# A change to a kernel

A Trainium2 kernel in raw Bass. Each change is traced through the code before it is run; then its result is given, and at the end why.

## The inputs

From the reference program:

~~~python
kernel_name = 'mk_conv_attn_hybrid_d2_conv_nhwc128_r4_d35eea'
~~~

The reference program's inputs, by name, type and shape:

~~~text
x: float32 [16, 32, 32, 32]
L0_conv_bias: float32 [1, 32, 1, 1]
L0_conv_up_filter: float32 [1, 1, 12, 12]
L0_conv_dn_filter: float32 [1, 1, 12, 12]
L1_attn_Wq: float32 [32, 32]
L1_attn_Wk: float32 [32, 32]
L1_attn_Wv: float32 [32, 32]
L1_ffn_gate_w: float32 [16, 32]
L1_ffn_gate_b: float32 [16]
L1_ffn_weight1: float32 [16, 33, 128]
L1_ffn_weight2: float32 [16, 129, 32]
~~~

## The kernel

This version passes the check below. Parts that the changes do not touch are left out, as marked.

~~~python
from contextlib import ExitStack
import numpy as np
import concourse.bass as bass
from concourse import mybir
F32 = mybir.dt.float32
F16 = mybir.dt.float16
BF16 = mybir.dt.bfloat16
ALU = mybir.AluOpType
ACT = mybir.ActivationFunctionType
X = mybir.AxisListType.X
B, H, W, C = 16, 32, 32, 32
S = H * W
P = 128
R = P // C
JW = W // R
BC = H * JW
GB = 4
G = B // GB
KT = S // P
HB = KT // R
TAPS = 12
NS = 7
SPAN = NS + R - 1
AROWS = 2 * NS + 1
TROW = 128
UP_AT, DN_AT = 58, 57
EW = 2 * W + 1
E_ = 16
HID = 128
GE = GB * E_
TOP = 8
SLOT = 1024
BANK = 512
NEG = -1.0e30
SLOPE, GAIN = 0.2, float(np.sqrt(2.0))
EPS = 1e-5
PACK = [[8], [7, 1], [6, 2], [5, 3], [4]]
NU = len(PACK)
def packed(u):
    at, out = 0, []
    for n in PACK[u]:
        out.append((n, at))
        at += n * P
    return out
UCOLS = [sum(p) * P for p in PACK]
UOFF = [sum(UCOLS[:u]) for u in range(NU)]
PCOLS = sum(UCOLS)
PLACE = {KT - n: UOFF[u] + at for u in range(NU) for n, at in packed(u)}
C_ID, C_Q, C_QREP, C_MASK, C_AVG, C_BD, C_BDE, C_HALF, C_SUM, C_COLS = 0, 128, 256, 384, 512, 640, 644, 648, 650, 652
def constants():
# ... lines 51 to 57 left out
    t[:C, C_QREP:C_QREP + P] = np.tile(q, (1, R))
    t[:, C_MASK:C_MASK + P] = np.triu(np.full((P, P), NEG), 1)
    t[:, C_AVG:C_AVG + P] = np.tile(np.eye(C), (R, R)) / R
# ... lines 61 to 63 left out
    t[C - 1::C, C_SUM:C_SUM + 2] = np.kron(np.eye(2), np.ones((2, 1)))
    return t
def schedule():
    ev = [("xT", 0), ("small", 0), ("gn_mean", 0), ("small", 1), ("gn_var", 0), ("small", 2), ("xT", 1), ("normalise", 0),
          ("xT", 2), ("xT", 3), ("dnT", 0), ("gn_mean", 1), ("gn_var", 1), ("normalise", 1)]
    for t in range(-7, B + 6):
        def on(n):
            return 0 <= n < B
        def put(batch, *e):
            if on(batch):
                ev.append(e)
        g5, g6, g7, g8 = ((t - k) // GB if (t - k) % GB == 0 and on(t - k) else None for k in (5, 6, 7, 8))
        if g5 is not None:
            ev += [("proj", g5, 0), ("proj", g5, 1), ("mean", g5)]
        put(t + 1, "score", t + 1, 0)
        put(t, "shift", t)
        if g5 is not None:
            ev.append(("dev", g5))
        if g7 is not None:
            ev += [("logit_exp", g7)]
        put(t + 7, "up", t + 7)
        put(t, "prob", t, 0)
        if g6 is not None:
            ev += [("uT", g6)]
        if g7 is not None:
            ev += [("route", g7)]
        put(t + 1, "score", t + 1, 1)
        put(t, "prob", t, 1)
        put(t, "low", t, 0)
        if g6 is not None:
            ev += [("logits", g6)]
        put(t + 7, "leak", t + 7)
        put(t - 1, "pv", t - 1)
        put(t + 1, "score", t + 1, 2)
        put(t, "prob", t, 2)
        put(t, "low", t, 1)
        if g6 is not None:
            ev += [("logit_max", g6)]
        if g8 is not None:
            ev += [("wT", g8)]
        put(t + 2, "zK", t + 2)
        put(t + 6, "down", t + 6)
        put(t + 1, "score", t + 1, 3)
        put(t, "prob", t, 3)
        put(t, "low", t, 2)
        put(t + 2, "yQ", t + 2)
        if g8 is not None:
            ev += [("pool", g8)]
        put(t + 1, "score", t + 1, 4)
        put(t, "prob", t, 4)
        put(t, "low", t, 3)
        put(t + 2, "zV", t + 2)
        if (t + 3) % GB == 0 and on(t + 3):
            g = (t + 3) // GB
            ev += [("tok", g), ("centred", g)]
        put(t + 1, "minus_max", t + 1)
        put(t, "low", t, 4)
        if (t + 3) % GB == 0 and on(t + 3):
            ev += [("split_z", g)]
            if g + 2 < G:
                ev += [("gn_mean", g + 2), ("gn_var", g + 2), ("normalise", g + 2)]
    ev += [("hidden", 0), ("experts", 0), ("turned", 0)] + [("scatter", g) for g in range(G)]
    return ev
EVENTS = schedule()
ON_A = ("xT", "small", "dnT", "gn_mean", "gn_var", "proj", "score", "uT", "shift", "down", "wT", "pool", "centred", "yQ",
        "experts", "turned", "scatter")
ON_B = ("up", "prob", "logits", "pv", "tok", "zK", "zV", "hidden")
A = {e: n for n, e in enumerate(e for e in EVENTS if e[0] in ON_A)}
BU = {e: n for n, e in enumerate(e for e in EVENTS if e[0] in ON_B)}
def hybrid_kernel(nc, x, bias, up_filter, dn_filter, Wq, Wk, Wv, gate_w, gate_b, weight1, weight2, out):
    def by_token(v):
        return v.rearrange("b h w c -> b (h w) c").rearrange("(g b) (a p r) c -> g p b a (r c)", g=G, a=2, r=R)
    x_tokens, out_tokens = by_token(x), by_token(out)
    cst_dram = nc.inline_tensor(constants(), name="shape_constants").ap()
    tables = nc.dram_tensor("filter_tables", (2, AROWS, TROW), F32, kind="Internal").ap()
    with ExitStack() as ctx:
        def sb(name, shape, dt=F32):
            return ctx.enter_context(nc.sbuf_tensor(name, shape, dt))
        def sem(name):
            return ctx.enter_context(nc.semaphore(name))
        cst = sb("cst", [P, C_COLS])
        ident = cst[:, C_ID:C_ID + P]
        ident_b = sb("ident_b", [P, P], BF16)
        mask_b = sb("mask_b", [P, P], BF16)
        ident_h = sb("ident_h", [P, P], F16)
# ... lines 149 to 160 left out
        UU = sb("UU", [P, SPAN, 2, 2 * W])
        D = sb("D", [P, NS, C])
        DD = sb("DD", [P, SPAN, R, C])
        y = sb("y", [P, 2, R, BC])
        tF = sb("tF", [P, SLOT])
        sq_z = sb("sq_z", [P, SLOT])
        zss = sb("zss", [P, 32])
        zrstd = sb("zrstd", [P, 32])
        z32 = sb("z32", [P, 32, C])
        z4 = sb("z4", [P, 32, 4, C], F16)
        zK = sb("zK", [P, 3, S], F16)
        yQ = sb("yQ", [P, 3, S], F16)
        zV = sb("zV", [P, 3, KT, 2 * C], F16)
        negmax = sb("negmax", [P, 2, KT])
        M4 = sb("M4", [P, KT, 4, C], F16)
        e32 = sb("e32", [P, 2, SLOT])
        Pp = sb("Pp", [P, 2, 2, PCOLS], F16)
        oT = sb("oT", [P, 2, S])
        t2_all = sb("t2_all", [P, G, SLOT])
        uT = sb("uT", [P, S])
# ... lines 181 to 193 left out
        wT = sb("wT", [P, KT, GE])
# ... lines 195 to 206 left out
        BB = sb("BB", [P, 4, C], F16)
# ... lines 208 to 213 left out
        def early_part(rows, at, n, a):
            return early[0:rows, at:at + a * n].rearrange("p (a t) -> p a t", a=a)
        upE = early_part(P, 0, EW, AROWS)
        upD = early_part(P, 1024, 2 * W, AROWS)
        dnE = early_part(C, 2048, 2 * W, AROWS)
        U = early[:, 3072:3072 + NS * P].rearrange("p (m q t) -> p m q t", m=NS, q=2)
# ... lines 220 to 223 left out
        psA = ctx.enter_context(nc.psum_tensor("psA", [P, 2, SLOT], F32))
        psB = ctx.enter_context(nc.psum_tensor("psB", [P, 2, SLOT], F32))
        def slot(e):
            return psA[:, A[e] % 2, :] if e in A else psB[:, BU[e] % 2, :]
# ... lines 228 to 232 left out
        dn_reversed = sem("dn_reversed")
        tables_stored = sem("tables_stored")
        toeplitz_loaded = sem("toeplitz_loaded")
        pads_zero = sem("pads_zero")
        fills_ready = sem("fills_ready")
        power_ready = sem("power_ready")
        masks_ready = sem("masks_ready")
        a_filled, a_drained = sem("a_filled"), sem("a_drained")
        b_filled, b_drained = sem("b_filled"), sem("b_drained")
        U_ready = sem("U_ready")
        UU_ready = sem("UU_ready")
# ... lines 244 to 248 left out
        y_ready = sem("y_ready")
        z_squared = sem("z_squared")
        z_var, z_rstd = sem("z_var"), sem("z_rstd")
        z_split = sem("z_split")
        z4_ready = sem("z4_ready")
        y_high = sem("y_high")
        max_ready = sem("max_ready")
        low_ready = sem("low_ready")
        t2_mean = sem("t2_mean")
        t2_centred = sem("t2_centred")
        t2_squared = sem("t2_squared")
# ... lines 260 to 265 left out
        result = sem("result")
        stored = sem("stored")
        dve_chain = sem("dve_chain")
        block = ctx.enter_context(nc.Block())
        @block.sync
        def _(sp):
            sp.dma_start(x_all[:, 0, :].rearrange("p (b a n) -> p b a n", b=GB, a=2), x_tokens[0]).then_inc(x_loaded[0], 16)
            sp.dma_start(cst[:, :], cst_dram).then_inc(cst_loaded, 16)
            sp.dma_start(wq_sb[:, :], Wq).then_inc(proj_loaded, 16)
            sp.dma_start(wk_sb[:, :], Wk).then_inc(proj_loaded, 16)
            sp.dma_start(wv_sb[:, :], Wv).then_inc(proj_loaded, 16)
            for b in range(GB):
                sp.dma_start(gw_sb[:, b, :], gate_w).then_inc(proj_loaded, 16)
            for g in range(1, G):
                sp.dma_start(x_all[:, g, :].rearrange("p (b a n) -> p b a n", b=GB, a=2), x_tokens[g]).then_inc(x_loaded[g], 16)
            for b in range(GB):
                sp.dma_start(gb_sb[E_ * b:E_ * b + E_, :], gate_b.rearrange("(e a) -> e a", a=1)).then_inc(proj_loaded, 16)
            sp.wait_ge(a_filled, A["down", B - 1] + 1)
            sp.dma_start(w1_sb, weight1.rearrange("e d h -> d e h")).then_inc(ffn_loaded, 16)
            sp.dma_start(w2_sb, weight2[:, 0:HID, :].rearrange("e h o -> h e o")).then_inc(ffn_loaded, 16)
            sp.dma_start(w2b_sb, weight2[:, HID:HID + 1, :].rearrange("e h o -> h e o")).then_inc(ffn_loaded, 16)
            for g in range(G):
                sp.wait_ge(result, g + 1)
                sp.dma_start(out_tokens[g], x_all[:, g, :].rearrange("p (b a n) -> p b a n", b=GB, a=2)).then_inc(stored, 16)
            sp.wait_ge(stored, 16 * G)
        @block.gpsimd
        def _(pool):
            nc.gpsimd.memset(pads[:, :, :], 0.0).then_inc(pads_zero, 1)
            nc.gpsimd.memset(dnrow[:, :], 0.0).then_inc(pads_zero, 1)
            nc.gpsimd.memset(power[:, :], -0.5).then_inc(power_ready, 1)
            nc.gpsimd.memset(UU[:, :, :, :], 0.0).then_inc(fills_ready, 1)
            nc.gpsimd.memset(DD[:, :, :, :], 0.0).then_inc(fills_ready, 1)
            nc.gpsimd.memset(z32[:, :, :], 1.0).then_inc(fills_ready, 1)
            nc.gpsimd.memset(M4[:, :, :, :], 0.0).then_inc(fills_ready, 1)
            nc.gpsimd.memset(pooled[:, :, :], 1.0).then_inc(fills_ready, 1)
            nc.gpsimd.memset(ones[:, :], 1.0).then_inc(fills_ready, 1)
            pool.wait_ge(power_ready, 1)
            def inverse_root(v, n):
                return nc.gpsimd.tensor_tensor(v, v, power[:, 0:1].broadcast_to([P, n]), ALU.pow)
            def image_input(g):
                pool.wait_ge(xn_ready, g + 1)
                if g == 0:
                    pool.wait_ge(filters_loaded, 48)
                if g >= 2:
                    pool.wait_ge(b_filled, BU["up", GB * (g - 1) - 1] + 1)
                nc.gpsimd.tensor_tensor(xin[:, g % 2, :].rearrange("p (b h j) -> p b h j", b=GB, h=H),
                                        x_all[:, g, :].rearrange("p (b h j) -> p b h j", b=GB, h=H),
                                        biasr[:, :].unsqueeze(1).unsqueeze(3).broadcast_to([P, GB, H, JW]),
                                        ALU.add).then_inc(xin_ready, 1)
            for e in EVENTS:
                name, g = e[0], e[1]
                if name == "gn_var":
                    pool.wait_ge(a_drained, A["gn_var", g] + 1)
                    inverse_root(grstd[:, g, :], GB).then_inc(g_rstd, 1)
                elif name == "normalise":
                    image_input(g)
                elif name == "centred":
                    pool.wait_ge(z_var, g + 1)
                    inverse_root(zrstd[:, :], 32).then_inc(z_rstd, 1)
                elif name == "split_z":
                    pool.wait_ge(z_split, g + 1)
                    nc.gpsimd.tensor_copy(z4[:, :, 2:4, :], z4[:, :, 0:2, :]).then_inc(z4_ready, 1)
                elif name == "mean":
                    pool.wait_ge(t2_mean, g + 1)
                    if g >= 1:
                        pool.wait_ge(a_filled, A["pool", g - 1] + 1)
                    nc.gpsimd.tensor_tensor(u[:, :, :].rearrange("p k (b c) -> p b k c", b=GB),
                                            t2_all[:, g, :].rearrange("p (b k c) -> p b k c", b=GB, k=KT),
                                            nmean[:, :].rearrange("p (b k) -> p b k", b=GB).unsqueeze(3).broadcast_to([P, GB, KT, C]),
                                            ALU.add).then_inc(t2_centred, 1)
                elif name == "dev":
                    v = u[:, :, :].rearrange("p k (b c) -> p (k b) c", c=C)
                    pool.wait_ge(t2_var, g + 1)
                    inverse_root(urstd[:, :], 32).then_inc(t2_rstd, 1)
                    pool.wait_ge(t2_rstd, g + 1)
                    nc.gpsimd.tensor_tensor(v, v, urstd[:, :].unsqueeze(2).broadcast_to([P, 32, C]), ALU.mult).then_inc(u_ready, 1)
        @block.scalar
        def _(act):
# ... lines 344 to 349 left out
            act.dma_start(tables.rearrange("f a t -> a f t"), pads[0:AROWS, :, :]).then_inc(tables_stored, 16)
            act.wait_ge(tables_stored, 16)
            up_src = bass.AP(tensor=tables.tensor, offset=0, ap=[[2, C], [TROW, AROWS], [1, EW]])
            dn_src = bass.AP(tensor=tables.tensor, offset=AROWS * TROW, ap=[[2, C], [TROW, AROWS], [1, 2 * W]])
            for b in range(R):
                act.dma_start(upE[C * b:C * b + C, :, :], up_src).then_inc(toeplitz_loaded, 16)
            act.dma_start(dnE[:, :, :], dn_src).then_inc(toeplitz_loaded, 16)
            for e in EVENTS:
                name, n = e[0], e[1]
                if e in BU:
                    act.wait_ge(b_filled, BU[e] + 1)
                if name == "up":
                    if n >= 2:
                        act.wait_ge(a_filled, A["down", n - 2] + 1)
                    nc.scalar.activation(y[:, n % 2, :, :].rearrange("p t n -> p (t n)"), slot(e), ACT.Copy).then_inc(b_drained, 1)
                elif name == "tok":
                    nc.scalar.activation(t2_all[:, n, :], slot(e), ACT.Copy).then_inc(b_drained, 1)
                elif name == "centred":
                    act.wait_ge(a_filled, A[e] + 1)
                    if n >= 1:
                        act.wait_ge(z_var, n)
                    nc.scalar.activation(sq_z[:, :], slot(e), ACT.Square).then_inc(z_squared, 1)
                elif name == "zK":
                    src = slot(e).bitcast(F16)[:, 0:S].rearrange("p (a r q) -> p a r q", a=2, r=R)
                    nc.scalar.activation(zK[:, n % 3, :].rearrange("p (a q r) -> p a r q", a=2, r=R), src,
                                         ACT.Copy).then_inc(b_drained, 1)
                elif name == "zV":
                    nc.scalar.activation(zV[:, n % 3, :, :].rearrange("p k d -> p (k d)"), slot(e).bitcast(F16)[:, 0:KT * 2 * C],
                                         ACT.Copy).then_inc(b_drained, 1)
                elif name == "yQ":
                    act.wait_ge(a_filled, A[e] + 1)
                    nc.scalar.activation(yQ[:, n % 3, :], slot(e), ACT.Copy).then_inc(y_high, 1)
                elif name == "prob":
                    m = NU * n + e[2]
                    if m >= 2:
                        act.wait_ge(low_ready, m - 1)
                    N = UCOLS[e[2]]
                    nc.scalar.activation(e32[:, m % 2, 0:N], slot(e)[:, 0:N], ACT.Exp)
                    nc.scalar.activation(Pp[:, n % 2, 0, UOFF[e[2]]:UOFF[e[2]] + N], slot(e)[:, 0:N], ACT.Exp).then_inc(b_drained, 1)
                elif name == "pv":
                    nc.scalar.activation(oT[64 * (n % 2):64 * (n % 2) + 64, n // 2 % 2, :], slot(e)[0:64, :],
                                         ACT.Copy).then_inc(b_drained, 1)
                elif name == "mean":
                    act.wait_ge(t2_centred, n + 1)
# ... lines 394 to 404 left out
        def _(dve):
            chained = [0]
            def link(ins):
                chained[0] += 1
                ins.then_inc(dve_chain, 1)
                dve.wait_ge(dve_chain, chained[0])
            def blocks(n, m, like, first=C_BD):
                return cst[0:like, first:first + n].unsqueeze(2).broadcast_to([like, n, m])
            dve.wait_ge(filters_loaded, 48)
            nc.vector.tensor_copy(pads[:, 1, DN_AT:DN_AT + TAPS], dnrow[:, ::-1]).then_inc(dn_reversed, 1)
            dve.wait_ge(cst_loaded, 16)
            nc.vector.tensor_copy(ident_b[:, :], ident).then_inc(masks_ready, 1)
            nc.vector.tensor_copy(mask_b[:, :], cst[:, C_MASK:C_MASK + P]).then_inc(masks_ready, 1)
            nc.vector.tensor_copy(ident_h[:, :], ident).then_inc(masks_ready, 1)
            for e in EVENTS:
                name, n = e[0], e[1]
                if e in A and name not in ("centred", "yQ"):
                    dve.wait_ge(a_filled, A[e] + 1)
                s = slot(e) if e in A else None
                if name == "xT":
                    nc.vector.tensor_copy(xF_all[:, n, :], s).then_inc(a_drained, 1)
                    dve.wait_ge(a_drained, A[e] + 1)
                    for b in range(GB):
                        link(nc.vector.bn_stats(stats[:, :], xF_all[:, n, BC * b:BC * b + BC]))
# ... lines 429 to 439 left out
                elif name == "normalise":
# ... lines 441 to 443 left out
                        ins = nc.vector.tensor_scalar(x_all[:, n, r], xF_all[:, n, r], gmean[:, n, b:b + 1], grstd[:, n, b:b + 1],
                                                      ALU.subtract, ALU.mult)
                    ins.then_inc(xn_ready, 1)
                    if n == 0:
                        dve.wait_ge(toeplitz_loaded, 16 * 5)
                        link(nc.vector.tensor_tensor(upD, upE[:, :, 0:2 * W], upE[:, :, 1:2 * W + 1], ALU.add))
                        nc.vector.tensor_tensor(U[:, :, 0, :], upD[:, 1:2 * NS:2, :], upD[:, 2:2 * NS + 1:2, :], ALU.add).then_inc(U_ready, 1)
                        nc.vector.tensor_tensor(U[:, :, 1, :], upD[:, 0:2 * NS - 1:2, :], upD[:, 1:2 * NS:2, :], ALU.add).then_inc(U_ready, 1)
                        dve.wait_ge(U_ready, 2)
                        dve.wait_ge(fills_ready, 6)
                        for r in range(R):
                            q = slice(C * r, C * r + C)
                            nc.vector.tensor_copy(UU[q, R - 1 - r:R - 1 - r + NS, :, :], U[q, :, :, :]).then_inc(UU_ready, 1)
                elif name == "small" and n == 0:
                    link(nc.vector.tensor_copy(wvT[:, :], s[0:C, 0:C]))
                    link(nc.vector.tensor_copy(A_sb[:, :], s[0:C, P:P + C]))
                    nc.vector.tensor_tensor(gateT[:, :, :], s[:, BANK:BANK + E_].unsqueeze(1).broadcast_to([P, GB, E_]),
                                            blocks(GB, E_, P), ALU.mult).then_inc(a_drained, 1)
                elif name == "small" and n == 1:
                    link(nc.vector.tensor_copy(T1[:, :, :], s[0:C, 0:C].unsqueeze(1).broadcast_to([C, R, C])))
# ... lines 464 to 473 left out
                    for r in range(R):
                        ins = nc.vector.tensor_copy(DD[:, r:r + NS, r, :], D[:, :, :])
                    ins.then_inc(a_drained, 1)
                elif name == "leak":
                    v = y[:, n % 2, :, :].rearrange("p t n -> p (t n)")
                    dve.wait_ge(b_drained, BU["up", n] + 1)
                    nc.vector.scalar_tensor_tensor(out=v, in0=v, scalar=SLOPE, in1=v, op0=ALU.mult, op1=ALU.max).then_inc(y_ready, 1)
                elif name == "down":
                    b = n % GB
                    nc.vector.scalar_tensor_tensor(out=tF[:, BC * b:BC * b + BC], in0=s[:, 0:BC], scalar=GAIN,
                                                   in1=xF_all[:, n // GB, BC * b:BC * b + BC], op0=ALU.mult, op1=ALU.add).then_inc(a_drained, 1)
                elif name == "centred":
                    dve.wait_ge(z_squared, n + 1)
                    link(nc.vector.tensor_reduce(zss[:, :], sq_z[:, :].rearrange("p (n c) -> p n c", c=C), X, ALU.add))
                    nc.vector.tensor_scalar(zrstd[:, :], zss[:, :], 1.0 / C, EPS, ALU.mult, ALU.add).then_inc(z_var, 1)
                elif name == "split_z":
                    s = slot(("centred", n)).rearrange("p (n c) -> p n c", c=C)
                    dve.wait_ge(z_rstd, n + 1)
                    if n >= 1:
                        dve.wait_ge(b_filled, BU["zK", GB * n - 1] + 1)
                    nc.vector.tensor_tensor(z32[:, :, 0:C - 1], s[:, :, 0:C - 1],
                                            zrstd[:, :].unsqueeze(2).broadcast_to([P, 32, C - 1]), ALU.mult).then_inc(a_drained, 1)
                    dve.wait_ge(a_drained, A["centred", n] + 1)
                    link(nc.vector.tensor_copy(z4[:, :, 0, :], z32[:, :, :]))
                    nc.vector.tensor_tensor(z4[:, :, 1, :], z32[:, :, :], z4[:, :, 0, :], ALU.subtract).then_inc(z_split, 1)
                elif name == "yQ":
                    dve.wait_ge(y_high, n + 1)
                    v = yQ[2 * C:P, n % 3, :]
                    nc.vector.tensor_tensor(v, s[2 * C:P, :], v, ALU.subtract).then_inc(a_drained, 1)
                elif name == "score":
                    for k, (m, at) in enumerate(packed(e[2])):
                        ins = nc.vector.tensor_reduce(negmax[:, n % 2, m - 1:m], s[:, at:at + P * m], X, ALU.max, negate=True)
                    ins.then_inc(a_drained, 1)
                elif name == "minus_max":
                    dve.wait_ge(a_drained, A["score", n, NU - 1] + 1)
                    v = negmax[:, n % 2, :].unsqueeze(2).broadcast_to([P, KT, 2])
                    link(nc.vector.tensor_copy(M4[:, :, 0:2, C - 1], v))
                    nc.vector.tensor_tensor(M4[:, :, 2:4, C - 1], v, M4[:, :, 0:2, C - 1], ALU.subtract).then_inc(max_ready, 1)
                elif name == "shift":
                    v = yQ[:, n % 3, :]
                    nc.vector.tensor_tensor(v, v, s.bitcast(F16)[:, 0:S], ALU.add).then_inc(a_drained, 1)
                elif name == "low":
                    m, N, o = NU * n + e[2], UCOLS[e[2]], UOFF[e[2]]
                    dve.wait_ge(b_drained, BU["prob", n, e[2]] + 1)
                    nc.vector.tensor_tensor(Pp[:, n % 2, 1, o:o + N], e32[:, m % 2, 0:N], Pp[:, n % 2, 0, o:o + N],
                                            ALU.subtract).then_inc(low_ready, 1)
                elif name == "proj":
                    sv = s.rearrange("p (k d) -> p k d", k=KT)
                    av = att[:, :].rearrange("p (b k c) -> p k b c", b=GB, k=KT)[:, :, 2 * e[2]:2 * e[2] + 2, :]
                    link(nc.vector.reciprocal(rsum[:, e[2], :, :], sv[:, :, 2 * C:2 * C + 2]))
                    nc.vector.tensor_tensor(av, sv[:, :, 0:2 * C].rearrange("p k (b c) -> p k b c", b=2),
                                            rsum[:, e[2], :, :].unsqueeze(3).broadcast_to([P, KT, 2, C]), ALU.mult).then_inc(a_drained, 1)
                elif name == "mean":
                    dve.wait_ge(a_drained, A["proj", n, 1] + 1)
                    dve.wait_ge(b_drained, BU["tok", n] + 1)
                    link(nc.vector.tensor_tensor(t2_all[:, n, :], t2_all[:, n, :], att[:, :], ALU.add))
                    link(nc.vector.tensor_reduce(nmean[:, :], t2_all[:, n, :].rearrange("p (n c) -> p n c", c=C), X, ALU.add))
                    nc.vector.tensor_scalar(nmean[:, :], nmean[:, :], -1.0 / C, None, ALU.mult).then_inc(t2_mean, 1)
                elif name == "dev":
                    dve.wait_ge(t2_squared, n + 1)
                    link(nc.vector.tensor_reduce(uss[:, :], sq_u[:, :].rearrange("p (n c) -> p n c", c=C), X, ALU.add))
                    nc.vector.tensor_scalar(urstd[:, :], uss[:, :], 1.0 / C, EPS, ALU.mult, ALU.add).then_inc(t2_var, 1)
# ... lines 536 to 567 left out
        def _(pe):
            def by_tile(v):
                w = v.rearrange("p (a q r) -> p a r q", a=2, r=R)
                return lambda k: w[:, k // R, k % R, :]
            def turn(s, src, idn, n=P):
                for k in range(KT):
                    ins = nc.tensor.transpose(s[:, n * k:n * k + n], src(k), idn)
                return ins
            def within(v, shift):
                return v.rearrange("p (h j) -> p h j", j=JW)[:, :, max(0, shift):JW + min(0, shift)]
            def convolve(out_cols, matrices):
                for i, (m, v, shift) in enumerate(sorted(matrices, key=lambda a: a[2] != 0)):
                    ins = nc.tensor.matmul(within(out_cols, -shift), m, within(v, shift), start=i == 0, stop=i == len(matrices) - 1)
                return ins
            def pieces(first, last):
                cuts = [first] + [c for c in (BANK,) if first < c < last] + [last]
                return list(zip(cuts, cuts[1:]))
            pe.wait_ge(cst_loaded, 16)
            for e in EVENTS:
# ... lines 587 to 613 left out
                elif name == "small":
                    pe.wait_ge(a_drained, A["small", 1] + 1)
                    ins = nc.tensor.matmul(s[:, 0:C], T1[:, :, :], cst[0:C, C_Q:C_Q + C], start=True, stop=True)
                elif name == "dnT":
                    pe.wait_ge(toeplitz_loaded, 16 * 5)
                    rows = dnE.rearrange("p a t -> p (a t)")
                    for m in range(NS):
                        ins = nc.tensor.matmul(s[:, C * m:C * m + C], rows[:, 2 * W * (2 * m + 1):2 * W * (2 * m + 3)], ident[0:C, 0:C],
# ... lines 622 to 631 left out
                elif name == "down":
                    pe.wait_ge(y_ready, n + 1)
                    if n == 0:
                        pe.wait_ge(a_drained, A["dnT", 0] + 1)
                    ins = convolve(s[:, 0:BC], [(DD[:, R * k + t + 3, :, :], y[:, n % 2, t, :], k) for k in (-1, 0, 1)
                                                for t in range(R) if 0 <= R * k + t + 3 < SPAN])
                elif name == "tok":
                    pe.wait_ge(a_drained, A["down", GB * n + GB - 1] + 1)
                    ins = turn(s, lambda k: tF[:, P * k:P * k + P], ident)
                elif name == "centred":
                    for k in range(KT):
                        ins = nc.tensor.matmul(s[:, P * k:P * k + P], tF[:, P * k:P * k + P], cst[:, C_Q:C_Q + P], start=True, stop=True)
                elif name == "zK":
                    pe.wait_ge(z4_ready, n // GB + 1)
                    if n == 0:
                        pe.wait_ge(masks_ready, 3)
                    ins = turn(s.bitcast(F16), lambda k: z4[:, KT * (n % GB) + k, :, :], ident_h[:, :])
                elif name == "zV":
                    ins = turn(s.bitcast(F16), lambda k: zK[0:2 * C, n % 3, P * k:P * k + P], ident_h[0:2 * C, 0:2 * C], 2 * C)
                elif name == "yQ":
                    pe.wait_ge(b_drained, BU["zK", n] + 1)
                    if n == 0:
                        pe.wait_ge(a_drained, A["small", 2] + 1)
# ... lines 655 to 678 left out
                            if diagonal:
                                ins = nc.tensor.matmul(s[:, lo:lo + P], mask_b[:, :], ident_b[:, :], start=False, stop=True)
                elif name == "pv":
                    pe.wait_ge(low_ready, NU * (n + 1))
                    pe.wait_ge(b_drained, BU["zV", n] + 1)
                    for i in range(2):
                        last = R * (i + 1) - 1
                        for j in range(last + 1):
                            q = max(P * j, BANK * i)
                            N = BANK * (i + 1) - q
# ... lines 689 to 734 left out
_INS = ['x', 'L0_conv_bias', 'L0_conv_up_filter', 'L0_conv_dn_filter', 'L1_attn_Wq', 'L1_attn_Wk', 'L1_attn_Wv',
        'L1_ffn_gate_w', 'L1_ffn_gate_b', 'L1_ffn_weight1', 'L1_ffn_weight2']
_OUTS = [((16, 32, 32, 32), 'float32')]
def kernel(**inputs):
# ... lines 739 to 744 left out
    for name in _INS:
        a = _np.ascontiguousarray(inputs[name])
        arrays[f"in_{name}_dram"] = a
        args.append(nc.dram_tensor(f"in_{name}_dram", a.shape, _mybir.dt.from_np(a.dtype), kind="ExternalInput").ap())
    for i, (shape, dtype) in enumerate(_OUTS):
        dt = _mybir.dt.from_np(_np.dtype(dtype))
        args.append(nc.dram_tensor(f"out_{i}_dram", shape, dt, kind="ExternalOutput").ap())
# ... lines 752 to 755 left out
~~~

## The check

Each version is built for the chip and then run in the instruction-level simulator with its race detector on. The run must end, and the outputs must be finite and agree with the reference within bounds. A version can fail by a data race, a semaphore race, a deadlock, NaN or inf, wrong values, a read of memory that it has not written, or a refusal by the build. The simulator fills memory that was never written with NaN and refuses most reads of bytes that still belong to an earlier tile. The race detector takes semaphore waits and drains, with what follows from them, as order. Queue order serves between TensorE's matmuls and transposes, except in the row-tile case below; on another engine it does not order a compute instruction's write after an earlier compute instruction's read, whatever the distance. It also counts as data races, when nothing orders them, two engines on one PSUM bank and 32-partition quadrant, reads included; two matmuls from different row tiles of one tiling mode into one bank and quadrant; and two Pool instructions in which different Q7 cores both read or both write the same 16 partitions, the cores being counted from each operand's start partition. A wait on an engine's compute instruction covers its earlier compute instructions. Most reads of SBUF or PSUM bytes last written under another tensor's name are refused, padding included.

## Change 1, to the kernel above

~~~diff
--- before.py
+++ after.py
@@ -29,6 +29,7 @@
 HID = 128
 GE = GB * E_
 TOP = 8
+POOL_LOW = (1, 3)
 SLOT = 1024
 BANK = 512
 NEG = -1.0e30
@@ -64,9 +65,9 @@
     t[C - 1::C, C_SUM:C_SUM + 2] = np.kron(np.eye(2), np.ones((2, 1)))
     return t
 def schedule():
-    ev = [("xT", 0), ("small", 0), ("gn_mean", 0), ("small", 1), ("gn_var", 0), ("small", 2), ("xT", 1), ("normalise", 0),
-          ("xT", 2), ("xT", 3), ("dnT", 0), ("gn_mean", 1), ("gn_var", 1), ("normalise", 1)]
-    for t in range(-7, B + 6):
+    ev = [("xT", 0), ("gn_mean", 0), ("gn_var", 0), ("normalise", 0), ("image", 0), ("UU", 0), ("small", 0), ("xT", 1), ("small", 1), ("xT", 2),
+          ("small", 2), ("dnT", 0)]
+    for t in range(-4, B + 6):
         def on(n):
             return 0 <= n < B
         def put(batch, *e):
@@ -77,55 +78,59 @@
             ev += [("proj", g5, 0), ("proj", g5, 1), ("mean", g5)]
         put(t + 1, "score", t + 1, 0)
         put(t, "shift", t)
+        put(t + 2, "split_z", t + 2)
         if g5 is not None:
             ev.append(("dev", g5))
         if g7 is not None:
             ev += [("logit_exp", g7)]
-        put(t + 7, "up", t + 7)
+        put(t + 4, "up", t + 4)
+        if t == -4:
+            ev += [("gn_mean", 1), ("gn_var", 1), ("normalise", 1), ("image", 1)]
+        if t == -3:
+            ev += [("xT", 3), ("gn_mean", 2), ("gn_var", 2), ("normalise", 2)]
+        if t == -2:
+            ev += [("gn_mean", 3), ("gn_var", 3), ("normalise", 3)]
+        put(t + 4, "leak", t + 4)
         put(t, "prob", t, 0)
         if g6 is not None:
             ev += [("uT", g6)]
         if g7 is not None:
             ev += [("route", g7)]
         put(t + 1, "score", t + 1, 1)
+        put(t, "low", t, 0)
         put(t, "prob", t, 1)
-        put(t, "low", t, 0)
+        put(t, "low", t, 1)
         if g6 is not None:
             ev += [("logits", g6)]
-        put(t + 7, "leak", t + 7)
         put(t - 1, "pv", t - 1)
         put(t + 1, "score", t + 1, 2)
         put(t, "prob", t, 2)
-        put(t, "low", t, 1)
+        put(t, "low", t, 2)
         if g6 is not None:
             ev += [("logit_max", g6)]
         if g8 is not None:
             ev += [("wT", g8)]
         put(t + 2, "zK", t + 2)
-        put(t + 6, "down", t + 6)
+        put(t + 3, "down", t + 3)
         put(t + 1, "score", t + 1, 3)
         put(t, "prob", t, 3)
-        put(t, "low", t, 2)
+        put(t, "low", t, 3)
         put(t + 2, "yQ", t + 2)
         if g8 is not None:
             ev += [("pool", g8)]
         put(t + 1, "score", t + 1, 4)
+        put(t + 1, "minus_max", t + 1)
         put(t, "prob", t, 4)
-        put(t, "low", t, 3)
+        put(t, "low", t, 4)
         put(t + 2, "zV", t + 2)
-        if (t + 3) % GB == 0 and on(t + 3):
-            g = (t + 3) // GB
-            ev += [("tok", g), ("centred", g)]
-        put(t + 1, "minus_max", t + 1)
-        put(t, "low", t, 4)
-        if (t + 3) % GB == 0 and on(t + 3):
-            ev += [("split_z", g)]
-            if g + 2 < G:
-                ev += [("gn_mean", g + 2), ("gn_var", g + 2), ("normalise", g + 2)]
+        put(t + 3, "tok", t + 3)
+        put(t + 3, "z_rstd", t + 3)
+        if t in (0, 4):
+            ev.append(("image", t // GB + 2))
     ev += [("hidden", 0), ("experts", 0), ("turned", 0)] + [("scatter", g) for g in range(G)]
     return ev
 EVENTS = schedule()
-ON_A = ("xT", "small", "dnT", "gn_mean", "gn_var", "proj", "score", "uT", "shift", "down", "wT", "pool", "centred", "yQ",
+ON_A = ("xT", "small", "dnT", "gn_mean", "gn_var", "proj", "score", "uT", "shift", "down", "wT", "pool", "yQ",
         "experts", "turned", "scatter")
 ON_B = ("up", "prob", "logits", "pv", "tok", "zK", "zV", "hidden")
 A = {e: n for n, e in enumerate(e for e in EVENTS if e[0] in ON_A)}
@@ -162,18 +167,20 @@
         D = sb("D", [P, NS, C])
         DD = sb("DD", [P, SPAN, R, C])
         y = sb("y", [P, 2, R, BC])
+        positive = sb("positive", [P, SLOT])
         tF = sb("tF", [P, SLOT])
-        sq_z = sb("sq_z", [P, SLOT])
-        zss = sb("zss", [P, 32])
-        zrstd = sb("zrstd", [P, 32])
-        z32 = sb("z32", [P, 32, C])
-        z4 = sb("z4", [P, 32, 4, C], F16)
+        sq_z = sb("sq_z", [P, BC])
+        centred = sb("centred", [P, BC])
+        zss = sb("zss", [P, KT])
+        zrstd = sb("zrstd", [P, KT])
+        z32 = sb("z32", [P, KT, C])
+        z4 = sb("z4", [P, 2, KT, 4, C], F16)
         zK = sb("zK", [P, 3, S], F16)
         yQ = sb("yQ", [P, 3, S], F16)
         zV = sb("zV", [P, 3, KT, 2 * C], F16)
         negmax = sb("negmax", [P, 2, KT])
         M4 = sb("M4", [P, KT, 4, C], F16)
-        e32 = sb("e32", [P, 2, SLOT])
+        e32 = sb("e32", [P, 3, SLOT])
         Pp = sb("Pp", [P, 2, 2, PCOLS], F16)
         oT = sb("oT", [P, 2, S])
         t2_all = sb("t2_all", [P, G, SLOT])
@@ -233,6 +240,7 @@
         dn_reversed = sem("dn_reversed")
         tables_stored = sem("tables_stored")
         toeplitz_loaded = sem("toeplitz_loaded")
+        dn_toeplitz_loaded = sem("dn_toeplitz_loaded")
         pads_zero = sem("pads_zero")
         fills_ready = sem("fills_ready")
         power_ready = sem("power_ready")
@@ -249,11 +257,11 @@
         y_ready = sem("y_ready")
         z_squared = sem("z_squared")
         z_var, z_rstd = sem("z_var"), sem("z_rstd")
-        z_split = sem("z_split")
+        z_scaled, z_split = sem("z_scaled"), sem("z_split")
         z4_ready = sem("z4_ready")
         y_high = sem("y_high")
         max_ready = sem("max_ready")
-        low_ready = sem("low_ready")
+        low_by_dve, low_by_pool = sem("low_by_dve"), sem("low_by_pool")
         t2_mean = sem("t2_mean")
         t2_centred = sem("t2_centred")
         t2_squared = sem("t2_squared")
@@ -266,6 +274,14 @@
         result = sem("result")
         stored = sem("stored")
         dve_chain = sem("dve_chain")
+        def low_part(queue, engine, n, i):
+            N, o = UCOLS[i], UOFF[i]
+            queue.wait_ge(b_drained, BU["prob", n, i] + 1)
+            return engine.tensor_tensor(Pp[:, n % 2, 1, o:o + N], e32[:, (NU * n + i) % 3, 0:N], Pp[:, n % 2, 0, o:o + N], ALU.subtract)
+        def low_count(n, i):
+            by_pool = i in POOL_LOW
+            mine = [j for j in range(NU) if (j in POOL_LOW) == by_pool]
+            return (low_by_pool if by_pool else low_by_dve), len(mine) * n + mine.index(i) + 1
         block = ctx.enter_context(nc.Block())
         @block.sync
         def _(sp):
@@ -276,6 +292,7 @@
             sp.dma_start(wv_sb[:, :], Wv).then_inc(proj_loaded, 16)
             for b in range(GB):
                 sp.dma_start(gw_sb[:, b, :], gate_w).then_inc(proj_loaded, 16)
+            sp.wait_ge(toeplitz_loaded, 16 * R)
             for g in range(1, G):
                 sp.dma_start(x_all[:, g, :].rearrange("p (b a n) -> p b a n", b=GB, a=2), x_tokens[g]).then_inc(x_loaded[g], 16)
             for b in range(GB):
@@ -317,14 +334,20 @@
                 if name == "gn_var":
                     pool.wait_ge(a_drained, A["gn_var", g] + 1)
                     inverse_root(grstd[:, g, :], GB).then_inc(g_rstd, 1)
-                elif name == "normalise":
+                elif name == "image":
                     image_input(g)
-                elif name == "centred":
+                elif name == "leak":
+                    v = y[:, g % 2, :, :].rearrange("p t n -> p (t n)")
+                    pool.wait_ge(b_drained, BU["up", g] + 1)
+                    nc.gpsimd.tensor_tensor(v, v, positive[:, :], ALU.add).then_inc(y_ready, 1)
+                elif name == "low" and e[2] in POOL_LOW:
+                    low_part(pool, nc.gpsimd, g, e[2]).then_inc(low_by_pool, 1)
+                elif name == "z_rstd":
                     pool.wait_ge(z_var, g + 1)
-                    inverse_root(zrstd[:, :], 32).then_inc(z_rstd, 1)
+                    inverse_root(zrstd[:, :], KT).then_inc(z_rstd, 1)
                 elif name == "split_z":
                     pool.wait_ge(z_split, g + 1)
-                    nc.gpsimd.tensor_copy(z4[:, :, 2:4, :], z4[:, :, 0:2, :]).then_inc(z4_ready, 1)
+                    nc.gpsimd.tensor_copy(z4[:, g % 2, :, 2:4, :], z4[:, g % 2, :, 0:2, :]).then_inc(z4_ready, 1)
                 elif name == "mean":
                     pool.wait_ge(t2_mean, g + 1)
                     if g >= 1:
@@ -353,7 +376,7 @@
             dn_src = bass.AP(tensor=tables.tensor, offset=AROWS * TROW, ap=[[2, C], [TROW, AROWS], [1, 2 * W]])
             for b in range(R):
                 act.dma_start(upE[C * b:C * b + C, :, :], up_src).then_inc(toeplitz_loaded, 16)
-            act.dma_start(dnE[:, :, :], dn_src).then_inc(toeplitz_loaded, 16)
+            act.dma_start(dnE[:, :, :], dn_src).then_inc(dn_toeplitz_loaded, 16)
             for e in EVENTS:
                 name, n = e[0], e[1]
                 if e in BU:
@@ -361,14 +384,19 @@
                 if name == "up":
                     if n >= 2:
                         act.wait_ge(a_filled, A["down", n - 2] + 1)
-                    nc.scalar.activation(y[:, n % 2, :, :].rearrange("p t n -> p (t n)"), slot(e), ACT.Copy).then_inc(b_drained, 1)
+                    nc.scalar.activation(y[:, n % 2, :, :].rearrange("p t n -> p (t n)"), slot(e), ACT.Copy, scale=SLOPE)
+                    if n >= 1:
+                        act.wait_ge(y_ready, n)
+                    nc.scalar.activation(positive[:, :], slot(e), ACT.Relu, scale=1.0 - SLOPE).then_inc(b_drained, 1)
                 elif name == "tok":
-                    nc.scalar.activation(t2_all[:, n, :], slot(e), ACT.Copy).then_inc(b_drained, 1)
-                elif name == "centred":
-                    act.wait_ge(a_filled, A[e] + 1)
+                    g, b = n // GB, n % GB
+                    nc.scalar.activation(t2_all[:, g, BC * b:BC * b + BC], slot(e)[:, 0:BC], ACT.Copy)
                     if n >= 1:
                         act.wait_ge(z_var, n)
-                    nc.scalar.activation(sq_z[:, :], slot(e), ACT.Square).then_inc(z_squared, 1)
+                    nc.scalar.activation(sq_z[:, :], slot(e)[:, BANK:BANK + BC], ACT.Square).then_inc(z_squared, 1)
+                    if n >= 1:
+                        act.wait_ge(z_split, n)
+                    nc.scalar.activation(centred[:, :], slot(e)[:, BANK:BANK + BC], ACT.Copy).then_inc(b_drained, 1)
                 elif name == "zK":
                     src = slot(e).bitcast(F16)[:, 0:S].rearrange("p (a r q) -> p a r q", a=2, r=R)
                     nc.scalar.activation(zK[:, n % 3, :].rearrange("p (a q r) -> p a r q", a=2, r=R), src,
@@ -381,10 +409,10 @@
                     nc.scalar.activation(yQ[:, n % 3, :], slot(e), ACT.Copy).then_inc(y_high, 1)
                 elif name == "prob":
                     m = NU * n + e[2]
-                    if m >= 2:
-                        act.wait_ge(low_ready, m - 1)
+                    if m >= 3:
+                        act.wait_ge(*low_count((m - 3) // NU, (m - 3) % NU))
                     N = UCOLS[e[2]]
-                    nc.scalar.activation(e32[:, m % 2, 0:N], slot(e)[:, 0:N], ACT.Exp)
+                    nc.scalar.activation(e32[:, m % 3, 0:N], slot(e)[:, 0:N], ACT.Exp)
                     nc.scalar.activation(Pp[:, n % 2, 0, UOFF[e[2]]:UOFF[e[2]] + N], slot(e)[:, 0:N], ACT.Exp).then_inc(b_drained, 1)
                 elif name == "pv":
                     nc.scalar.activation(oT[64 * (n % 2):64 * (n % 2) + 64, n // 2 % 2, :], slot(e)[0:64, :],
@@ -418,7 +446,7 @@
             nc.vector.tensor_copy(ident_h[:, :], ident).then_inc(masks_ready, 1)
             for e in EVENTS:
                 name, n = e[0], e[1]
-                if e in A and name not in ("centred", "yQ"):
+                if e in A and name != "yQ":
                     dve.wait_ge(a_filled, A[e] + 1)
                 s = slot(e) if e in A else None
                 if name == "xT":
@@ -444,16 +472,16 @@
                         ins = nc.vector.tensor_scalar(x_all[:, n, r], xF_all[:, n, r], gmean[:, n, b:b + 1], grstd[:, n, b:b + 1],
                                                       ALU.subtract, ALU.mult)
                     ins.then_inc(xn_ready, 1)
-                    if n == 0:
-                        dve.wait_ge(toeplitz_loaded, 16 * 5)
-                        link(nc.vector.tensor_tensor(upD, upE[:, :, 0:2 * W], upE[:, :, 1:2 * W + 1], ALU.add))
-                        nc.vector.tensor_tensor(U[:, :, 0, :], upD[:, 1:2 * NS:2, :], upD[:, 2:2 * NS + 1:2, :], ALU.add).then_inc(U_ready, 1)
-                        nc.vector.tensor_tensor(U[:, :, 1, :], upD[:, 0:2 * NS - 1:2, :], upD[:, 1:2 * NS:2, :], ALU.add).then_inc(U_ready, 1)
-                        dve.wait_ge(U_ready, 2)
-                        dve.wait_ge(fills_ready, 6)
-                        for r in range(R):
-                            q = slice(C * r, C * r + C)
-                            nc.vector.tensor_copy(UU[q, R - 1 - r:R - 1 - r + NS, :, :], U[q, :, :, :]).then_inc(UU_ready, 1)
+                elif name == "UU":
+                    dve.wait_ge(toeplitz_loaded, 16 * R)
+                    link(nc.vector.tensor_tensor(upD, upE[:, :, 0:2 * W], upE[:, :, 1:2 * W + 1], ALU.add))
+                    nc.vector.tensor_tensor(U[:, :, 0, :], upD[:, 1:2 * NS:2, :], upD[:, 2:2 * NS + 1:2, :], ALU.add).then_inc(U_ready, 1)
+                    nc.vector.tensor_tensor(U[:, :, 1, :], upD[:, 0:2 * NS - 1:2, :], upD[:, 1:2 * NS:2, :], ALU.add).then_inc(U_ready, 1)
+                    dve.wait_ge(U_ready, 2)
+                    dve.wait_ge(fills_ready, 6)
+                    for r in range(R):
+                        q = slice(C * r, C * r + C)
+                        nc.vector.tensor_copy(UU[q, R - 1 - r:R - 1 - r + NS, :, :], U[q, :, :, :]).then_inc(UU_ready, 1)
                 elif name == "small" and n == 0:
                     link(nc.vector.tensor_copy(wvT[:, :], s[0:C, 0:C]))
                     link(nc.vector.tensor_copy(A_sb[:, :], s[0:C, P:P + C]))
@@ -474,28 +502,25 @@
                     for r in range(R):
                         ins = nc.vector.tensor_copy(DD[:, r:r + NS, r, :], D[:, :, :])
                     ins.then_inc(a_drained, 1)
-                elif name == "leak":
-                    v = y[:, n % 2, :, :].rearrange("p t n -> p (t n)")
-                    dve.wait_ge(b_drained, BU["up", n] + 1)
-                    nc.vector.scalar_tensor_tensor(out=v, in0=v, scalar=SLOPE, in1=v, op0=ALU.mult, op1=ALU.max).then_inc(y_ready, 1)
                 elif name == "down":
                     b = n % GB
                     nc.vector.scalar_tensor_tensor(out=tF[:, BC * b:BC * b + BC], in0=s[:, 0:BC], scalar=GAIN,
                                                    in1=xF_all[:, n // GB, BC * b:BC * b + BC], op0=ALU.mult, op1=ALU.add).then_inc(a_drained, 1)
-                elif name == "centred":
+                elif name == "z_rstd":
                     dve.wait_ge(z_squared, n + 1)
                     link(nc.vector.tensor_reduce(zss[:, :], sq_z[:, :].rearrange("p (n c) -> p n c", c=C), X, ALU.add))
                     nc.vector.tensor_scalar(zrstd[:, :], zss[:, :], 1.0 / C, EPS, ALU.mult, ALU.add).then_inc(z_var, 1)
                 elif name == "split_z":
-                    s = slot(("centred", n)).rearrange("p (n c) -> p n c", c=C)
+                    s = centred[:, :].rearrange("p (n c) -> p n c", c=C)
+                    dve.wait_ge(b_drained, BU["tok", n] + 1)
                     dve.wait_ge(z_rstd, n + 1)
-                    if n >= 1:
-                        dve.wait_ge(b_filled, BU["zK", GB * n - 1] + 1)
+                    if n >= 2:
+                        dve.wait_ge(b_filled, BU["zK", n - 2] + 1)
                     nc.vector.tensor_tensor(z32[:, :, 0:C - 1], s[:, :, 0:C - 1],
-                                            zrstd[:, :].unsqueeze(2).broadcast_to([P, 32, C - 1]), ALU.mult).then_inc(a_drained, 1)
-                    dve.wait_ge(a_drained, A["centred", n] + 1)
-                    link(nc.vector.tensor_copy(z4[:, :, 0, :], z32[:, :, :]))
-                    nc.vector.tensor_tensor(z4[:, :, 1, :], z32[:, :, :], z4[:, :, 0, :], ALU.subtract).then_inc(z_split, 1)
+                                            zrstd[:, :].unsqueeze(2).broadcast_to([P, KT, C - 1]), ALU.mult).then_inc(z_scaled, 1)
+                    dve.wait_ge(z_scaled, n + 1)
+                    link(nc.vector.tensor_copy(z4[:, n % 2, :, 0, :], z32[:, :, :]))
+                    nc.vector.tensor_tensor(z4[:, n % 2, :, 1, :], z32[:, :, :], z4[:, n % 2, :, 0, :], ALU.subtract).then_inc(z_split, 1)
                 elif name == "yQ":
                     dve.wait_ge(y_high, n + 1)
                     v = yQ[2 * C:P, n % 3, :]
@@ -512,11 +537,8 @@
                 elif name == "shift":
                     v = yQ[:, n % 3, :]
                     nc.vector.tensor_tensor(v, v, s.bitcast(F16)[:, 0:S], ALU.add).then_inc(a_drained, 1)
-                elif name == "low":
-                    m, N, o = NU * n + e[2], UCOLS[e[2]], UOFF[e[2]]
-                    dve.wait_ge(b_drained, BU["prob", n, e[2]] + 1)
-                    nc.vector.tensor_tensor(Pp[:, n % 2, 1, o:o + N], e32[:, m % 2, 0:N], Pp[:, n % 2, 0, o:o + N],
-                                            ALU.subtract).then_inc(low_ready, 1)
+                elif name == "low" and e[2] not in POOL_LOW:
+                    low_part(dve, nc.vector, n, e[2]).then_inc(low_by_dve, 1)
                 elif name == "proj":
                     sv = s.rearrange("p (k d) -> p k d", k=KT)
                     av = att[:, :].rearrange("p (b k c) -> p k b c", b=GB, k=KT)[:, :, 2 * e[2]:2 * e[2] + 2, :]
@@ -525,7 +547,7 @@
                                             rsum[:, e[2], :, :].unsqueeze(3).broadcast_to([P, KT, 2, C]), ALU.mult).then_inc(a_drained, 1)
                 elif name == "mean":
                     dve.wait_ge(a_drained, A["proj", n, 1] + 1)
-                    dve.wait_ge(b_drained, BU["tok", n] + 1)
+                    dve.wait_ge(b_drained, BU["tok", GB * n + GB - 1] + 1)
                     link(nc.vector.tensor_tensor(t2_all[:, n, :], t2_all[:, n, :], att[:, :], ALU.add))
                     link(nc.vector.tensor_reduce(nmean[:, :], t2_all[:, n, :].rearrange("p (n c) -> p n c", c=C), X, ALU.add))
                     nc.vector.tensor_scalar(nmean[:, :], nmean[:, :], -1.0 / C, None, ALU.mult).then_inc(t2_mean, 1)
@@ -579,6 +601,9 @@
                 for i, (m, v, shift) in enumerate(sorted(matrices, key=lambda a: a[2] != 0)):
                     ins = nc.tensor.matmul(within(out_cols, -shift), m, within(v, shift), start=i == 0, stop=i == len(matrices) - 1)
                 return ins
+            def image_cols(n, k):
+                at = BC * (n % GB) + P * k
+                return tF[:, at:at + P]
             def pieces(first, last):
                 cuts = [first] + [c for c in (BANK,) if first < c < last] + [last]
                 return list(zip(cuts, cuts[1:]))
@@ -615,7 +640,7 @@
                     pe.wait_ge(a_drained, A["small", 1] + 1)
                     ins = nc.tensor.matmul(s[:, 0:C], T1[:, :, :], cst[0:C, C_Q:C_Q + C], start=True, stop=True)
                 elif name == "dnT":
-                    pe.wait_ge(toeplitz_loaded, 16 * 5)
+                    pe.wait_ge(dn_toeplitz_loaded, 16)
                     rows = dnE.rearrange("p a t -> p (a t)")
                     for m in range(NS):
                         ins = nc.tensor.matmul(s[:, C * m:C * m + C], rows[:, 2 * W * (2 * m + 1):2 * W * (2 * m + 3)], ident[0:C, 0:C],
@@ -636,16 +661,16 @@
                     ins = convolve(s[:, 0:BC], [(DD[:, R * k + t + 3, :, :], y[:, n % 2, t, :], k) for k in (-1, 0, 1)
                                                 for t in range(R) if 0 <= R * k + t + 3 < SPAN])
                 elif name == "tok":
-                    pe.wait_ge(a_drained, A["down", GB * n + GB - 1] + 1)
-                    ins = turn(s, lambda k: tF[:, P * k:P * k + P], ident)
-                elif name == "centred":
-                    for k in range(KT):
-                        ins = nc.tensor.matmul(s[:, P * k:P * k + P], tF[:, P * k:P * k + P], cst[:, C_Q:C_Q + P], start=True, stop=True)
+                    pe.wait_ge(a_drained, A["down", n] + 1)
+                    for k in range(HB):
+                        nc.tensor.transpose(s[:, P * k:P * k + P], image_cols(n, k), ident)
+                    for k in range(HB):
+                        ins = nc.tensor.matmul(s[:, BANK + P * k:BANK + P * k + P], image_cols(n, k), cst[:, C_Q:C_Q + P], start=True, stop=True)
                 elif name == "zK":
-                    pe.wait_ge(z4_ready, n // GB + 1)
+                    pe.wait_ge(z4_ready, n + 1)
                     if n == 0:
                         pe.wait_ge(masks_ready, 3)
-                    ins = turn(s.bitcast(F16), lambda k: z4[:, KT * (n % GB) + k, :, :], ident_h[:, :])
+                    ins = turn(s.bitcast(F16), lambda k: z4[:, n % 2, k, :, :], ident_h[:, :])
                 elif name == "zV":
                     ins = turn(s.bitcast(F16), lambda k: zK[0:2 * C, n % 3, P * k:P * k + P], ident_h[0:2 * C, 0:2 * C], 2 * C)
                 elif name == "yQ":
@@ -679,7 +704,8 @@
                             if diagonal:
                                 ins = nc.tensor.matmul(s[:, lo:lo + P], mask_b[:, :], ident_b[:, :], start=False, stop=True)
                 elif name == "pv":
-                    pe.wait_ge(low_ready, NU * (n + 1))
+                    pe.wait_ge(low_by_dve, (NU - len(POOL_LOW)) * (n + 1))
+                    pe.wait_ge(low_by_pool, len(POOL_LOW) * (n + 1))
                     pe.wait_ge(b_drained, BU["zV", n] + 1)
                     for i in range(2):
                         last = R * (i + 1) - 1
~~~

### Trace

1. Hunks in order.
- `POOL_LOW = (1, 3)`: new constant.
- `schedule`: `t` starts at -4. New events are "image", "UU" and "z_rstd"; `tok` and `split_z` become per image; `up`, `leak`, `down`, `low`, `minus_max` and the gn events move.
- `ON_A` loses "centred".
- Buffers: `positive` and `centred` are new; `sq_z`, `zss`, `zrstd`, `z32` shrink; `z4` gets two slots; `e32` gets three.
- Semaphores: `dn_toeplitz_loaded`, `z_scaled`, `low_by_dve`, `low_by_pool`; `low_ready` goes.
- SP waits for `toeplitz_loaded` at 64 before x 1..3.
- Pool takes image, leak, two lows, z_rstd, split_z.
- Activation: scaled Copy plus Relu; tok has three reads; prob uses `m % 3`.
- DVE: UU event, z_rstd, split_z from SBUF, three lows, mean's tok index.
- PE: tok does two transposes and two matmuls; zK, dnT and pv waits change.

2. Space. `positive` +4096, `e32` +4096, `centred` +1024; `sq_z` -3072, `z32` -3072, `z4` 8192 to 4096, `zss` and `zrstd` -192. The net is -1216 bytes per partition, so no space question arises. Semaphores grow by three.

3. Coverage of the loop. With `range(-4, 22)`, up 0 is at t=-4, down 0 and tok 0 at -3, split_z 0 and zK 0 at -2, score 0 at -1, prob 0 at 0. `g8` for group 3 falls at t=20. Every image gets each event once.

4. Startup. Does the new SP wait close a cycle? `toeplitz_loaded` gets 4x16 from activation-queue DMAs issued before that queue's event loop, after `tables_stored`. The pads need the DVE reversal, which needs `filters_loaded`; the SP block loads no filters, and the printed increments of x and gb are not among its prerequisites. Lines 344-349 are left out. The semaphore now has exactly 64 increments, so 64 means all four landed; the dnE load has its own semaphore, waited for in full at 16. No partial DMA count is used.

5. Early events. DVE runs xT 0, gn_mean 0, gn_var 0, normalise 0, UU, small 0. UU waits for 64, links upD, waits `U_ready` 2 and `fills_ready` 6 before UU. Pool's six fills precede its loop. The later writes to `DD` (dnT) and `z32` also follow that wait. The hidden gn and small lines cannot be read; printed uses index gmean and grstd by `n`.

6. Images and `xin`. Image 2 ends t=0 and waits for up 3, filled at t=-1. Image 3 ends t=4 and waits for up 7, filled at t=3. Up 8 is at t=4, up 12 at t=8, each after its image. Normalise 2 and 3 are at t=-3 and -2. All waits point backwards.

7. Leak. Value: 0.2x + relu(0.8x) gives x for positive x and 0.2x otherwise, which equals the old maximum. Does activation overwrite `positive` while Pool reads it? Up n holds the Relu behind `y_ready >= n`, raised by leak n-1. Leak n-1 precedes up n in the event list, so the wait can be met. `y[n % 2]` is rewritten after `A["down", n - 2] + 1`, which itself follows leak n-2. Pool waits for `b_drained` of up n, on the second activation, covering the first. All Pool operands are SBUF at partition 0; only activation reads the PSUM slot.

8. The `e32` rotation. m=3 reuses slot 0 and waits for low (0,0), `low_by_dve` 1. m=4 waits for (0,1), `low_by_pool` 1. m=5 waits for (0,2), DVE 2; m=6 for (0,3), Pool 2; m=7 for (0,4), DVE 3. m=8 waits for (1,0), DVE 4 = 3*1+0+1. Last, m=79: (15,1), Pool 31. Each semaphore has one incrementing engine, and low m-3 is always earlier in the events.

9. `Pp` with two writers. The column ranges `o:o + N` are disjoint. Low n overwrites what pv n-2 read; `b_drained` of prob n follows `b_filled` of prob n, and PE issued pv n-2 at t=n-1, earlier. Prob n's write over half 0 follows lows n-2 through pv n-2's waits. pv 0 asks for 3 and 2, pv 15 for 48 and 32, the totals.

10. tok. BC=256, HB=2: transposes fill columns 0..255, matmuls 512..767, within banks 0 and 1 of the slot. `tF` at 256b+128k matches the old tile 2b+k, and `t2_all` receives the same columns. Down n rewrites `tF` after its own `a_filled`, which covers tok n-4. Activation reads only written columns, and `b_drained` sits on its last read, once per event.

11. The z chain, where same-engine write after read is not ordered by queue on DVE. `sq_z`: Square n waits `z_var` n, after the reduce n-1. `zss`: its rewrite waits `z_squared` n+1, which carries that same `z_var` n. `zrstd`: read by the multiply of split_z n-1, rewritten in z_rstd n after `dve.wait_ge(z_scaled, n)` had passed in split_z n-1. Pool's in-place pow n-1 is ordered by `z_rstd`.

12. `z32` is the delicate one: the subtract of split_z n-1 reads it and nothing waits on DVE right after. Is the multiply n ordered? Copy into `centred` for tok n waits `z_split` n; its `b_drained` is then waited for by `dve.wait_ge(b_drained, BU["tok", n] + 1)` before the multiply. The path exists. `centred` itself is protected by the same `z_split` n.

13. `z4[n % 2]`: DVE waits for zK n-2, which had `z4_ready` n-1, so Pool's copy is done too. Pool writes 2:4 after `z_split` n+1. Group index 8b+4k+r equals the old one. zK n waits `z4_ready` n+1; split_z n is earlier in the same t.

14. Removed drain. The old "centred" increment went to `a_drained`; the event left `ON_A` as well, so positions and increments still agree. In B, tok gives one increment per event.

15. minus_max earlier. M4 for n+1 is written after DVE waited for shift n at the top of the same t; it waits for score (n+1,4), just before it. negmax n is rewritten two images later, after shift n, which followed `max_ready`.

16. Deadlock over the queues. In one t: split_z t+2, up and leak t+4, probs and lows, zK, down t+3, tok, z_rstd. Each wait names an earlier event or an earlier stage of its own event. tok n's `z_split` n comes from split_z n-1 at the top of the same t. mean g at t=4g+5 waits for tok 4g+3 at t=4g.

17. Operand rules. Copy and Relu use immediate scales; the Trainium skill's ScalarE page gives `func(scale * in + bias)` and puts relu and copy in every table set. Pool's subtract mixes F32 and F16 inputs in SBUF; no printed rule is broken. Later reuse of the `early` region and the w1 buffers is in left-out lines, but w1 still loads after down 15, the last use of the filter side.

18. Weighing. No fault was found. The riskiest new access is the rewrite of `z32`, closed by the tok `b_drained` wait that carries `z_split`. Remaining doubt lies in left-out lines around gn, small and aliased buffers. The forecast is a pass.

Verdict before the run: it passes the check (chance of passing: 83 in 100).

### Result

The version passed the check.

## Why change 1 passed

A near version failed with a data race:

~~~text
PsumBankConflict: PSUM bank conflict (core 0): DVE READ(psA) and the earlier PE WRITE(psA) both use PSUM bank 0, partitions 0-31, and nothing orders them: the earlier instruction is PE instruction #143 and engine DVE is only synchronized with PE instructions through #132.
Prior Instruction I-2141 :  PE Matmult wait:S[a_drained]>=21 out=[dt.float32@psA_set:[[2048, 128], [1, 512]]] in=[dt.float16@zK_set:[[3072, 128], [1, 512]], dt.float16@yQ_set+768:[[3072, 128], [1, 128]]] start_tensor_calc=True stop_tensor_calc=True tile_size=(128, 128) tile_position=(0, 0) 
[cut]
~~~

From that version to this one (the hunks that bear on the fault; 3 others are left out):

~~~diff
--- before.py
+++ after.py
@@ -125,5 +125,5 @@
         put(t + 2, "zV", t + 2)
         put(t + 3, "tok", t + 3)
-        put(t + 3, "centred", t + 3)
+        put(t + 3, "z_rstd", t + 3)
         if t in (0, 4):
             ev.append(("image", t // GB + 2))
@@ -131,5 +131,5 @@
     return ev
 EVENTS = schedule()
-ON_A = ("xT", "small", "dnT", "gn_mean", "gn_var", "proj", "score", "uT", "shift", "down", "wT", "pool", "centred", "yQ",
+ON_A = ("xT", "small", "dnT", "gn_mean", "gn_var", "proj", "score", "uT", "shift", "down", "wT", "pool", "yQ",
         "experts", "turned", "scatter")
 ON_B = ("up", "prob", "logits", "pv", "tok", "zK", "zV", "hidden")
@@ -171,4 +171,5 @@
         tF = sb("tF", [P, SLOT])
         sq_z = sb("sq_z", [P, BC])
+        centred = sb("centred", [P, BC])
         zss = sb("zss", [P, KT])
         zrstd = sb("zrstd", [P, KT])
@@ -389,10 +390,12 @@
                     nc.scalar.activation(positive[:, :], slot(e), ACT.Relu, scale=1.0 - SLOPE).then_inc(b_drained, 1)
                 elif name == "tok":
-                    nc.scalar.activation(t2_all[:, n // GB, BC * (n % GB):BC * (n % GB) + BC], slot(e)[:, 0:BC], ACT.Copy).then_inc(b_drained, 1)
-                elif name == "centred":
-                    act.wait_ge(a_filled, A[e] + 1)
+                    g, b = n // GB, n % GB
+                    nc.scalar.activation(t2_all[:, g, BC * b:BC * b + BC], slot(e)[:, 0:BC], ACT.Copy)
                     if n >= 1:
                         act.wait_ge(z_var, n)
-                    nc.scalar.activation(sq_z[:, :], slot(e)[:, 0:BC], ACT.Square).then_inc(z_squared, 1)
+                    nc.scalar.activation(sq_z[:, :], slot(e)[:, BANK:BANK + BC], ACT.Square).then_inc(z_squared, 1)
+                    if n >= 1:
+                        act.wait_ge(z_split, n)
+                    nc.scalar.activation(centred[:, :], slot(e)[:, BANK:BANK + BC], ACT.Copy).then_inc(b_drained, 1)
                 elif name == "zK":
                     src = slot(e).bitcast(F16)[:, 0:S].rearrange("p (a r q) -> p a r q", a=2, r=R)
@@ -504,16 +507,17 @@
                     nc.vector.scalar_tensor_tensor(out=tF[:, BC * b:BC * b + BC], in0=s[:, 0:BC], scalar=GAIN,
                                                    in1=xF_all[:, n // GB, BC * b:BC * b + BC], op0=ALU.mult, op1=ALU.add).then_inc(a_drained, 1)
-                elif name == "centred":
+                elif name == "z_rstd":
                     dve.wait_ge(z_squared, n + 1)
                     link(nc.vector.tensor_reduce(zss[:, :], sq_z[:, :].rearrange("p (n c) -> p n c", c=C), X, ALU.add))
                     nc.vector.tensor_scalar(zrstd[:, :], zss[:, :], 1.0 / C, EPS, ALU.mult, ALU.add).then_inc(z_var, 1)
                 elif name == "split_z":
-                    s = slot(("centred", n))[:, 0:BC].rearrange("p (n c) -> p n c", c=C)
+                    s = centred[:, :].rearrange("p (n c) -> p n c", c=C)
+                    dve.wait_ge(b_drained, BU["tok", n] + 1)
                     dve.wait_ge(z_rstd, n + 1)
                     if n >= 2:
                         dve.wait_ge(b_filled, BU["zK", n - 2] + 1)
                     nc.vector.tensor_tensor(z32[:, :, 0:C - 1], s[:, :, 0:C - 1],
-                                            zrstd[:, :].unsqueeze(2).broadcast_to([P, KT, C - 1]), ALU.mult).then_inc(a_drained, 1)
-                    dve.wait_ge(a_drained, A["centred", n] + 1)
+                                            zrstd[:, :].unsqueeze(2).broadcast_to([P, KT, C - 1]), ALU.mult).then_inc(z_scaled, 1)
+                    dve.wait_ge(z_scaled, n + 1)
                     link(nc.vector.tensor_copy(z4[:, n % 2, :, 0, :], z32[:, :, :]))
                     nc.vector.tensor_tensor(z4[:, n % 2, :, 1, :], z32[:, :, :], z4[:, n % 2, :, 0, :], ALU.subtract).then_inc(z_split, 1)
@@ -660,9 +664,7 @@
                     pe.wait_ge(a_drained, A["down", n] + 1)
                     for k in range(HB):
-                        ins = nc.tensor.transpose(s[:, P * k:P * k + P], image_cols(n, k), ident)
-                elif name == "centred":
-                    pe.wait_ge(a_drained, A["down", n] + 1)
+                        nc.tensor.transpose(s[:, P * k:P * k + P], image_cols(n, k), ident)
                     for k in range(HB):
-                        ins = nc.tensor.matmul(s[:, P * k:P * k + P], image_cols(n, k), cst[:, C_Q:C_Q + P], start=True, stop=True)
+                        ins = nc.tensor.matmul(s[:, BANK + P * k:BANK + P * k + P], image_cols(n, k), cst[:, C_Q:C_Q + P], start=True, stop=True)
                 elif name == "zK":
                     pe.wait_ge(z4_ready, n + 1)
~~~

A counting semaphore could most easily have broken here. The message shows a PE wait `a_drained >= 21`, and `a_drained` counts drains without naming a slot. It protects a slot only if DVE drains psA in the order of `A`.

Change 1 moves `put(t + 2, "split_z", t + 2)` behind `score` and `shift`. In the near version "centred" was still in `ON_A`, and `split_z` read `slot(("centred", n))` and gave its drain.

By recount of the event list there, centred 1 has index 20, score (0,0) 21 and score (0,1) 22. Centred 1 and score (0,1) share slot 0. Twenty earlier drains plus that of score (0,0) make 21, so PE refills slot 0 before `split_z` 1 reads it. The message shows that wait on a zK by yQ matmul in bank 0. The DVE reader is not printed; it is likely the multiply of `split_z`.

The passing version takes "centred" out of `ON_A`. `tok` writes the product at `s[:, BANK + P * k:BANK + P * k + P]` in psB, and activation copies it to `centred` before `.then_inc(b_drained, 1)` in the same event. `split_z` then reads only SBUF and signals `z_scaled`. The counting rule comes from the code; the bank conflict comes from the message and the PSUM page.

On a chip. No chip run of this version is shown, and a pass in the simulator leaves that open.

The trace in hindsight. The forecast was right. Step 14 came closest: it saw that "centred" left `ON_A` together with its drain, but it checked only that the numbers of positions and increments agree. It never asked whether drains come in index order once `split_z` follows `score`. Steps 10 to 12 closed the new psB drain and the `centred` and `z32` rewrites correctly. Step 15 rests on left-out PE waits for `max_ready`, and steps 5 and 17 leave gn and buffer reuse to left-out lines; the result settles those for the simulator only.

To carry over. When a change moves the read that drains a PSUM slot later in a schedule, check that no other drain on the same counting semaphore now comes before it, since the count can release a slot that is still unread.
